# A change to a kernel

A Trainium2 kernel in Tile. Each change is traced through the code before it is run; then its result is given, and at the end why.

## The inputs

From the reference program:

~~~python
kernel_name = 'mk_decoder_preln_d1_seqx_r4_682b52'
~~~

The reference program's inputs, by name, type and shape:

~~~text
x: float32 [8, 512, 256]
ctx_1024: float32 [8, 64, 256]
mask_BxSxS2_if1: int32 [8, 512, 64]
L0_attn_w_qkv: float32 [768, 256]
L0_attn_w_out: float32 [256, 256]
L0_xattn_Wq: float32 [256, 256]
L0_xattn_bq: float32 [256]
L0_xattn_Wk: float32 [256, 256]
L0_xattn_bk: float32 [256]
L0_xattn_Wv: float32 [256, 256]
L0_xattn_bv: float32 [256]
L0_xattn_Wo: float32 [256, 256]
L0_xattn_bo: float32 [256]
L0_ffn_Wqkv: float32 [768, 256]
L0_ffn_bqkv: float32 [768]
L0_ffn_Wo: float32 [256, 256]
L0_ffn_bo: float32 [256]
L0_ffn_g1: float32 [256]
L0_ffn_be1: float32 [256]
L0_ffn_g2: float32 [256]
L0_ffn_be2: float32 [256]
L0_ffn_Wg: float32 [8, 256]
L0_ffn_W1: float32 [8, 256, 1024]
L0_ffn_b1: float32 [8, 1024]
L0_ffn_W2: float32 [8, 1024, 256]
L0_ffn_b2: float32 [8, 256]
~~~

## The kernel

This version passes the check below. Parts that the changes do not touch are left out, as marked.

~~~python
# ... lines 1 to 10 stand in the diff
PSUM = bass.MemoryType.PSUM
B, S, D = 8, 512, 256
P = 128
NC = S // P
H, HD = 16, 16
NKC = 64
PRE = 16
FH, FHD = 4, 64
E, DF = 8, 1024
NFC = DF // P
GP = P // B
NG = 4
NBLK = S // (GP * NG)
EPS = 1e-5
NEG = -1e30
NGRP = S // GP
NT = (B * S + E * (P - 1)) // P
ROW = 2 * D + 1
# ... lines 29 to 43 stand in the diff
    nc.sync.dma_start(cst, a["consts"])
    ident = cst[:, C_ID : C_ID + P]
    blk = cst[:, C_BM : C_BM + P]
    mask_e = cst[:, C_MISC : C_MISC + 1]
    mask_o = cst[:, C_MISC + 1 : C_MISC + 2]
    upto_q = const.tile([P, P], I32, name="upto_q")
    nc.vector.tensor_copy(upto_q, cst[:, C_TRI : C_TRI + P])
    upto_k = cst[:, C_TRI + P : C_TRI + 2 * P]
    nhalf = const.tile([P, NG], F32, name="nhalf")
# ... lines 53 to 58 left out
        t = pool.tile([P, n], F32, name="col_" + name)
        nc.sync.dma_start(t, ap.rearrange("(c p) -> p c", p=P), allow_slow_non_contiguous=True)
        return t
    def weights(pool, name):
        n = a[name].shape[1]
# ... lines 64 to 85 stand in the diff
                nc.vector.tensor_copy(dst[:, hf, :], ps.rearrange("p i t -> p (i t)"))
            else:
                nc.scalar.copy(dst[:, hf, :], ps.rearrange("p i t -> p (i t)"))
    def project(ps, w, o0, xT):
        for k in range(2):
            nc.tensor.matmul(ps, w[:, k, o0 : o0 + P], xT[:, k, :], start=k == 0, stop=k == 1)
    def project_rows(ps, w, o0, xT, t0):
        for k in range(2):
            nc.tensor.matmul(
                ps, xT[:, k, t0 : t0 + P], w[:, k, o0 : o0 + D], start=k == 0, stop=k == 1
# ... lines 96 to 116 stand in the diff
        xwo = weights(wp, "xwo")
        xbk = col(wp, a["xbk"], 2, "xbk")
# ... lines 119 to 135 stand in the diff
                for k in range(2):
                    nc.tensor.matmul(
                        ps[r * 64 : (r + 1) * 64, :D],
                        ctxT[:, k, b * NKC : (b + 1) * NKC],
                        xwv[:, k, :],
# ... lines 141 to 143 left out
            for r in range(2):
                rows = slice(r * 64, (r + 1) * 64)
                nc.vector.tensor_tensor(
                    vc[rows, b, :, r * HD : (r + 1) * HD],
                    ps[rows, :D].rearrange("p (j d) -> p j d", d=2 * HD)[:, :, r * HD : (r + 1) * HD],
                    xbv[rows].rearrange("p (j d) -> p j d", d=2 * HD)[:, :, r * HD : (r + 1) * HD],
                    ALU.add,
                )
        vzs = []
# ... lines 153 to 171 stand in the diff
                ps = ps_m.tile([P, 2, D], F32, tag="m")
                for i in range(2):
                    project_rows(ps[:, i, :], wqkv, 2 * D, xT, (2 * c2 + i) * P)
# ... lines 175 to 184 stand in the diff
                    nc.tensor.matmul(
                        ps[:, hf, :],
                        cst[:PRE, C_REP : C_REP + P],
                        vz[:PRE, 0, r, hf * P : (hf + 1) * P],
                        start=r == 0,
                        stop=r == 1,
                    )
                nc.vector.tensor_tensor(
                    kg[:, hf, :].rearrange("p (j r k) -> p j r k", r=2, k=PRE),
                    kz[:, hf, :, :PRE].unsqueeze(1).to_broadcast([P, 4, 2, PRE]),
                    blk.rearrange("p (j r k) -> p j r k", r=2, k=PRE),
                    ALU.mult,
                )
# ... lines 198 to 228 stand in the diff
            for jj in range(2):
                s4 = s[:, 4 * jj : 4 * jj + 4, :P].rearrange("p (j r) k -> p j r k", r=2)
                if c == 0:
                    nc.vector.tensor_tensor(
                        s4,
                        ps[jj][:, :, :, 0, :],
                        cst[:, C_CUR : C_CUR + P].unsqueeze(1).unsqueeze(1).to_broadcast([P, 2, 2, P]),
                        ALU.add,
                    )
                else:
                    nc.scalar.copy(s4, ps[jj][:, :, :, 0, :])
                    nc.vector.copy_predicated(
                        s4,
                        upto_q.unsqueeze(1).unsqueeze(1).to_broadcast([P, 2, 2, P]),
# ... lines 243 to 256 stand in the diff
                    s[:PRE, :, :PRE],
                    s[:PRE, :, :PRE],
                    cst[:PRE, C_CUR : C_CUR + PRE].unsqueeze(1).to_broadcast([PRE, 8, PRE]),
                    ALU.add,
# ... lines 261 to 266 stand in the diff
                    s[:, h, :nk],
                    s[:, h, :nk],
                    AF.Exp,
# ... lines 270 to 284 stand in the diff
                    nc.vector.tensor_copy(pT[:, hs, :], pt)
                else:
                    nc.scalar.copy(pT[:, hs, :], pt)
                if c:
                    nc.gpsimd.tensor_tensor(
                        pc[:, hs, :],
                        pT[:, hs, :],
# ... lines 292 to 423 stand in the diff
    fbqkv = col(wp, a["fbqkv"][: 2 * D], 4, "fbqkv")
    fbv = wp.tile([P, D], F32, name="fbv")
    nc.sync.dma_start(fbv, a["fbqkv"][2 * D :].partition_broadcast(P))
    fbo = row_bcast(wp, "fbo")
    g1, be1, g2, be2 = (row_bcast(wp, n) for n in ("g1", "be1", "g2", "be2"))
    wg = weights(wp, "wg")
    w2 = wp.tile([P, E, NFC, D], F32, name="w2")
    for e in range(E):
        nc.gpsimd.dma_start(w2[:, e], a["W2"][e].rearrange("(c p) d -> p c d", p=P))
    fx = ctx.enter_context(tc.tile_pool(name="fx", bufs=2))
    fs = ctx.enter_context(tc.tile_pool(name="fs", bufs=2))
    fh = ctx.enter_context(tc.tile_pool(name="fh", bufs=10))
    ws = ctx.enter_context(tc.tile_pool(name="ws", bufs=3))
    mo = ctx.enter_context(tc.tile_pool(name="mo", bufs=2))
    tb = []
    for i in range(3):
        tb.append(wp.tile([P, ROW], F32, name=f"tb{i}"))
        nc.gpsimd.memset(tb[i], 0.0)
    ones = wp.tile([P, P], F32, name="ones")
    nc.gpsimd.memset(ones, 1.0)
    seen = wp.tile([P, E], F32, name="seen0")
    nc.gpsimd.memset(seen, 0.0)
    def over_tiles(row):
        return row.unsqueeze(1).to_broadcast([P, NG, D])
    for n in range(NBLK):
        x2 = fx.tile([P, NG, D], F32, tag="x2", name=f"x2_{n}")
        for g in range(NG):
            p0 = (n * NG + g) * GP
            nc.sync.dma_start(x2[:, g, :], x2d[:, p0 : p0 + GP, :])
        yr = fx.tile([P, NG, ROW], F32, tag="y", name=f"y_{n}")
# ... lines 454 to 460 stand in the diff
            ps = ps_f.tile([P, 512], F32, tag="a")
            project(ps, fwqkv, hf * P, xT)
            t = fh.tile([P, 512], F32, tag="h")
            nc.vector.tensor_scalar(t, ps, fbqkv[:, hf : hf + 1], 0.125, ALU.add, ALU.mult)
            qT.append(t)
            ps = ps_f.tile([P, 512], F32, tag="a")
            project(ps, fwqkv, D + hf * P, xT)
            t = fh.tile([P, 512], F32, tag="h")
            nc.scalar.activation(t, ps, AF.Identity, bias=fbqkv[:, 2 + hf : 3 + hf])
            kT.append(t)
        vs = []
        for gg in range(NG // 2):
            ps = ps_m.tile([P, 2, D], F32, tag="m")
            for i in range(2):
                project_rows(ps[:, i, :], fwqkv, 2 * D, xT, (2 * gg + i) * P)
            t = fh.tile([P, 2, D], F32, tag="h")
            nc.vector.tensor_tensor(t, ps, fbv.unsqueeze(1).to_broadcast([P, 2, D]), ALU.add)
            vs.append(t)
        for g in range(NG):
            t0 = g * P
            s = fs.tile([P, FH, P], F32, tag="s")
            s4 = s.rearrange("p (f r) t -> p f r t", r=2)
            for r in range(2):
                rows = slice(64 * r, 64 * r + 64)
                ps = ps_f.tile([P, 2, P], F32, tag="a")
                for hf in range(2):
                    nc.tensor.matmul(
                        ps[:, hf, :],
                        qT[hf][rows, t0 : t0 + P],
                        kT[hf][rows, t0 : t0 + P],
# ... lines 491 to 493 left out
                nc.vector.tensor_tensor(
                    s4[:, :, r, :],
                    ps,
                    cst[:, C_FM : C_FM + P].unsqueeze(1).to_broadcast([P, 2, P]),
                    ALU.add,
                )
            nm = small.tile([P, FH], F32, tag="fnm")
            nc.vector.tensor_reduce(nm, s, AX.X, ALU.max, negate=True)
            sm = small.tile([P, FH], F32, tag="fsm")
            for h in range(FH):
                nc.scalar.activation(
                    s[:, h, :], s[:, h, :], AF.Exp, bias=nm[:, h : h + 1], accum_out=sm[:, h : h + 1]
# ... lines 506 to 512 stand in the diff
            nc.scalar.copy(pT, pt)
            av = ps_m.tile([P, 2, P], F32, tag="m")
            for h in range(FH):
                hf, r = divmod(h, 2)
                nc.tensor.matmul(
                    av[64 * r : 64 * r + 64, hf, :],
                    vs[g // 2][:, g % 2, h * FHD : (h + 1) * FHD],
                    pT[:, h, :],
# ... lines 521 to 523 left out
            oT = fs.tile([P, 2, P], F32, tag="oT")
            nc.vector.tensor_copy(oT, av)
            ps = ps_m.tile([P, D], F32, tag="m")
            project_rows(ps, fwo, 0, oT, 0)
            nc.vector.tensor_tensor(y[:, g, :], ps, y[:, g, :], ALU.add)
        layernorm(y, y)
        nc.gpsimd.tensor_tensor(y, y, over_tiles(g1), ALU.mult)
        nc.gpsimd.tensor_tensor(y, y, over_tiles(be1), ALU.add)
        nc.gpsimd.tensor_tensor(yr[:, :, D : 2 * D], x2, over_tiles(be2), ALU.add)
        nc.vector.tensor_copy(
# ... lines 534 to 540 stand in the diff
                nc.tensor.matmul(
                    ps[:, g, :], yT[:, k, g * P : (g + 1) * P], wg[:, k, :], start=k == 0, stop=k == 1
                )
        lg = small.tile([P, NG, E], F32, tag="lg")
        nc.vector.tensor_copy(lg, ps)
        top = small.tile([P, NG], F32, tag="top")
        mk = small.tile([P, NG, E], F32, tag="emk")
        for i in range(2):
            nc.vector.tensor_reduce(top, lg, AX.X, ALU.max)
            nc.vector.tensor_tensor(
                mk, lg, top.unsqueeze(2).to_broadcast([P, NG, E]), ALU.is_equal
            )
# ... lines 553 to 559 stand in the diff
            )
            nc.tensor.matmul(pr[:, g, :], ones, seen, start=False, stop=True)
            nseen = small.tile([P, E], F32, tag="seen", name=f"seen{n}_{g}")
            nc.vector.tensor_tensor(nseen, seen, mk[:, g, :], ALU.add)
            seen = nseen
        rk = small.tile([P, NG, E], F32, tag="rk")
        nc.vector.tensor_tensor(
            rk, pr, cst[:, C_E4 : C_E4 + E].unsqueeze(1).to_broadcast([P, NG, E]), ALU.add
        )
        nc.vector.tensor_tensor(rk, rk, mk, ALU.mult)
        slot = small.tile([P, NG], F32, tag="slot")
        nc.vector.tensor_reduce(slot, rk, AX.X, ALU.add)
        sloti = small.tile([P, NG], I32, tag="sloti")
        nc.vector.tensor_copy(sloti, slot)
        for g in range(NG):
            nc.gpsimd.indirect_dma_start(
                out=rows_d,
                out_offset=bass.IndirectOffsetOnAxis(ap=sloti[:, g : g + 1], axis=0),
# ... lines 578 to 584 stand in the diff
    def by_pairs(n, m, name):
        return wp.tile([P, n, m], F32, name=name)
    t8 = by_pairs(E, NGRP, "t8")
    nc.vector.tensor_tensor(
        t8,
        cnt.unsqueeze(2).to_broadcast([P, E, NGRP]),
        cst[:, C_128 : C_128 + NGRP].unsqueeze(1).to_broadcast([P, E, NGRP]),
        ALU.is_gt,
    )
    nt = wp.tile([P, E], F32, name="nt")
    nc.vector.tensor_reduce(nt, t8, AX.X, ALU.add)
    sc = by_pairs(E, E, "sc")
    nc.vector.tensor_tensor(
        sc,
        nt.unsqueeze(1).to_broadcast([P, E, E]),
        cst[:, C_SCAN : C_SCAN + E * E].rearrange("p (a b) -> p a b", b=E),
        ALU.mult,
    )
    first = wp.tile([P, E], F32, name="first")
    nc.vector.tensor_reduce(first, sc, AX.X, ALU.add)
    last = wp.tile([P, E], F32, name="last")
    nc.vector.tensor_tensor(last, first, nt, ALU.add)
    tiles = cst[:, C_TILE : C_TILE + NT].unsqueeze(2).to_broadcast([P, NT, E])
    own = by_pairs(NT, E, "own")
    nc.vector.tensor_tensor(own, tiles, first.unsqueeze(1).to_broadcast([P, NT, E]), ALU.is_ge)
# ... lines 610 to 630 left out
    nc.vector.tensor_tensor(tmp8, own, off.unsqueeze(1).to_broadcast([P, NT, E]), ALU.mult)
    src = wp.tile([P, NT], F32, name="src")
    nc.vector.tensor_reduce(src, tmp8, AX.X, ALU.add)
    nc.vector.tensor_tensor(src, src, pos, ALU.add)
    nc.vector.tensor_tensor(src, src, void, ALU.add)
    srci = wp.tile([P, NT], I32, name="srci")
    nc.vector.tensor_copy(srci, src)
    for i in range(NT):
# ... lines 639 to 645 left out
        nc.sync.dma_start(
            b2, a["b2"][bass.ds(e_sp, 1)].to_broadcast([P, D])
        )
        t = tb[i % len(tb)]
        nc.gpsimd.indirect_dma_start(
            out=t.bitcast(I32),
            out_offset=None,
            in_=rows_d,
            in_offset=bass.IndirectOffsetOnAxis(ap=srci[:, i : i + 1], axis=0),
            bounds_check=E * B * S - 1,
            oob_is_err=False,
# ... lines 657 to 663 stand in the diff
        nc.vector.tensor_copy(tT, pt)
        h = mo.tile([P, NFC, P], F32, tag="h")
        for f4 in range(2):
            ps = ps_f.tile([P, 4, P], F32, tag="a")
# ... lines 668 to 673 left out
            for j in range(4):
# ... lines 675 to 677 left out
                else:
                    nc.vector.tensor_scalar(h[:, f, :], ps[:, j, :], b1[:, f : f + 1], 0.0, ALU.add, ALU.max)
        ps = ps_m.tile([P, D], F32, tag="m")
# ... lines 681 to 685 left out
        nc.gpsimd.tensor_tensor(r, t[:, :D], b2, ALU.add)
        nc.vector.tensor_tensor(r, ps, r, ALU.add)
# ... lines 688 to 697 left out
        nc.gpsimd.indirect_dma_start(
# ... lines 699 to 702 left out
            bounds_check=B * S - 1,
            oob_is_err=False,
        )
def _constants():
    import numpy as np
    i = np.arange(P)
    c = np.zeros((P, C_N), np.float32)
    c[:, C_ID : C_ID + P] = np.eye(P)
    far = np.float32(NEG)
    cur = np.where(i[None, :] <= i[:, None], 0, far)
# ... lines 713 to 716 left out
    c[:, C_BM : C_BM + P] = i[:, None] // HD == i[None, :] // HD
    c[:, C_FM : C_FM + P] = np.where(i[:, None] % GP == i[None, :] % GP, 0, far)
    c[:PRE, C_REP : C_REP + P] = i[:PRE, None] == i[None, :] % PRE
    c[:, C_REV : C_REV + E] = np.arange(E, 0, -1)
    c[:, C_LT : C_LT + P] = i[:, None] < i[None, :]
    c[:, C_TOK : C_TOK + NGRP] = (i // GP * S + i % GP)[:, None] + GP * np.arange(NGRP)
    c[:, C_POS : C_POS + NT] = i[:, None] + P * np.arange(NT)
    c[:, C_TILE : C_TILE + NT] = np.arange(NT)
# ... lines 725 to 730 stand in the diff
def build(nc, arrays):
    args = {
        name: nc.dram_tensor(f"in_{name}", v.shape, mybir.dt.from_np(v.dtype), kind="ExternalInput").ap()
        for name, v in arrays.items()
    }
    out = nc.dram_tensor("out_0", (B, S, D), F32, kind="ExternalOutput").ap()
    with tile.TileContext(nc) as tc:
        decoder_kernel(tc, args, out)
def layout(i):
    import numpy as np
    def t(name):
        return np.ascontiguousarray(np.asarray(i[name]).T)
    def v(name):
        return np.ascontiguousarray(np.asarray(i[name]))
    return {
# ... lines 746 to 751 stand in the diff
        "xwq": t("L0_xattn_Wq"),
        "xbq": v("L0_xattn_bq"),
        "xwk": t("L0_xattn_Wk"),
        "xbk": v("L0_xattn_bk"),
        "xwv": t("L0_xattn_Wv"),
        "xbv": v("L0_xattn_bv"),
        "xwo": t("L0_xattn_Wo"),
# ... lines 759 to 769 left out
        "b1": np.ascontiguousarray(v("L0_ffn_b1").reshape(E, NFC, P).transpose(0, 2, 1)),
# ... lines 771 to 773 left out
def kernel(**inputs):
    import concourse.bacc as bacc
    from concourse.bass_utils import run_bass_kernel_spmd
# ... lines 777 to 781 left out
~~~

## The check

Each version is built for the chip and then run in the instruction-level simulator with its race detector on. The run must end, and the outputs must be finite and agree with the reference within bounds. A version can fail by a data race, a semaphore race, a deadlock, NaN or inf, wrong values, a read of memory that it has not written, or a refusal by the build. The simulator fills memory that was never written with NaN and refuses most reads of bytes that still belong to an earlier tile. Tile gives a tile its slot at its first write; tiles of one tag take their slots in the order in which the code first writes them, while other ready work may be reordered; a deadlock over slots is found when the kernel is built.

## Change 1, to the kernel above

~~~diff
--- before.py
+++ after.py
@@ -1,10 +1,11 @@
-from contextlib import ExitStack
+from contextlib import ExitStack, contextmanager
 import concourse.bass as bass
 import concourse.tile as tile
 from concourse import mybir
 from concourse._compat import with_exitstack
 F32 = mybir.dt.float32
 I32 = mybir.dt.int32
+BF16 = mybir.dt.bfloat16
 AF = mybir.ActivationFunctionType
 ALU = mybir.AluOpType
 AX = mybir.AxisListType
@@ -29,15 +30,42 @@
 FAR = 1 << 20
 C_ID, C_CUR, C_TRI, C_BM, C_FM, C_REP, C_REV, C_MISC = (0, 128, 256, 512, 768, 896, 1024, 1032)
 C_LT, C_TOK, C_POS, C_TILE, C_128, C_SCAN, C_E4 = (1036, 1164, 1196, 1236, 1276, 1308, 1372)
-C_N = 1380
+C_H32, C_OF32, C_SELX = (1380, 1636, 1892)
+C_N = 2148
+@contextmanager
+def in_order(tc):
+    traced = tc.nc.cur_bb.bb.instructions
+    before = len(traced)
+    yield
+    et = mybir.EngineType
+    last = {et.PE: None, et.DVE: None, et.Activation: None, et.Pool: None}
+    for i in list(traced)[before:]:
+        if i.engine in last:
+            if last[i.engine] is not None:
+                tc.add_manual_dep(
+                    i,
+                    last[i.engine].name,
+                    mybir.DependencyInfo(mybir.DependencyClass.NoSync, mybir.DependencyReason.DATA),
+                    reason="in_order",
+                )
+            last[i.engine] = i
+def in_steps(works):
+    step = 0
+    works = sorted(works, key=lambda w: w[0])
+    active = []
+    while works or active:
+        while works and works[0][0] <= step:
+            active.insert(0, works.pop(0)[1])
+        for w in list(active):
+            if next(w, StopIteration) is StopIteration:
+                active.remove(w)
+        step += 1
 @with_exitstack
 def decoder_kernel(ctx: ExitStack, tc: tile.TileContext, a: dict, out: bass.AP):
     nc = tc.nc
     dram = ctx.enter_context(tc.tile_pool(name="dram", bufs=1, space=bass.MemoryType.DRAM))
     const = ctx.enter_context(tc.tile_pool(name="const", bufs=1))
     small = ctx.enter_context(tc.tile_pool(name="small", bufs=4))
-    ps_t = ctx.enter_context(tc.tile_pool(name="ps_t", bufs=2, space=PSUM))
-    ps_m = ctx.enter_context(tc.tile_pool(name="ps_m", bufs=2, space=PSUM))
     x2d = dram.tile([B, S, D], F32, name="x2d")
     rows_d = dram.tile([E * B * S, ROW], I32, name="rows_d")
     cst = const.tile([P, C_N], F32, name="cst")
@@ -64,22 +92,23 @@
         t = pool.tile([P, 2, n], F32, name="w_" + name)
         nc.sync.dma_start(t, a[name].rearrange("(k p) o -> p k o", p=P))
         return t
-    def layernorm(dst, src):
+    def layernorm(dst, src, engine=nc.vector):
         st = small.tile([P, NG, 6], F32, tag="st")
         mv = small.tile([P, NG, 2], F32, tag="mv")
         rs = small.tile([P, NG], F32, tag="rs")
         for i in range(NG):
             nc.vector.bn_stats(st[:, i, :], src[:, i, :])
+        for i in range(NG):
             nc.vector.bn_aggr(mv[:, i, :], st[:, i, :])
         nc.vector.tensor_scalar(rs, mv[:, :, 1], EPS, None, ALU.add)
         nc.gpsimd.tensor_tensor(rs, rs, nhalf, ALU.pow)
         for i in range(NG):
-            nc.vector.tensor_scalar(
+            engine.tensor_scalar(
                 dst[:, i, :], src[:, i, :], mv[:, i, 0:1], rs[:, i : i + 1], ALU.subtract, ALU.mult
             )
-    def transposed(dst, src):
+    def transposed(dst, src, pool):
         for hf in range(2):
-            ps = ps_t.tile([P, NG, P], F32, tag="tr")
+            ps = pool.tile([P, NG, P], F32, tag="m")
             for i in range(NG):
                 nc.tensor.transpose(ps[:, i, :], src[:, i, hf * P : (hf + 1) * P], ident)
             if hf == 0:
@@ -96,21 +125,15 @@
             )
     with ExitStack() as p1:
         ps_a = p1.enter_context(tc.tile_pool(name="ps_a", bufs=2, space=PSUM))
+        ps_m = p1.enter_context(tc.tile_pool(name="ps_m", bufs=4, space=PSUM))
         wp = p1.enter_context(tc.tile_pool(name="wp1", bufs=1))
         act = p1.enter_context(tc.tile_pool(name="act", bufs=2))
-        xact = p1.enter_context(tc.tile_pool(name="xact", bufs=1))
-        sp = p1.enter_context(tc.tile_pool(name="sp", bufs=3))
-        ptp = p1.enter_context(tc.tile_pool(name="ptp", bufs=3))
+        one = p1.enter_context(tc.tile_pool(name="one", bufs=1))
+        sp = p1.enter_context(tc.tile_pool(name="sp", bufs=4))
+        ptp = p1.enter_context(tc.tile_pool(name="ptp", bufs=2))
         tmp = p1.enter_context(tc.tile_pool(name="tmp", bufs=4))
-        def load_x(b):
-            xb = act.tile([P, NC, D], F32, tag="xb", name=f"xb{b}")
-            nc.sync.dma_start(xb, a["x"][b].rearrange("(c p) d -> p c d", p=P))
-            return xb
-        x_next = load_x(0)
         wqkv = weights(wp, "wqkv")
         wout = weights(wp, "wout")
-        ctxT = wp.tile([P, 2, B * NKC], F32, name="ctxT")
-        nc.sync.dma_start(ctxT, a["ctxT"].rearrange("(k p) t -> p k t", p=P))
         xwk = weights(wp, "xwk")
         xwv = weights(wp, "xwv")
         xwq = weights(wp, "xwq")
@@ -119,17 +142,39 @@
         xbq = col(wp, a["xbq"], 2, "xbq")
         xbv = row_bcast(wp, "xbv")
         xbo = row_bcast(wp, "xbo")
-        def project2(w, o0, xT):
-            ps = ps_a.tile([P, 2, 512], F32, tag="a")
-            for hf in range(2):
-                project(ps[:, hf, :], w, o0 + hf * P, xT)
-            return ps
-        kc = wp.tile([P, 2, B * NKC], F32, name="kc")
-        ps = project2(xwk, 0, ctxT)
-        for hf in range(2):
-            nc.vector.tensor_scalar(kc[:, hf, :], ps[:, hf, :], xbk[:, hf : hf + 1], None, ALU.add)
+        ident_b = wp.tile([P, P], BF16, name="ident_b")
+        nc.vector.tensor_copy(ident_b, ident)
+        twice_b = wp.tile([NKC, 2, NKC], BF16, name="twice_b")
+        nc.vector.tensor_copy(
+            twice_b, cst[:NKC, C_ID : C_ID + NKC].unsqueeze(1).to_broadcast([NKC, 2, NKC])
+        )
+        selx_b = wp.tile([P, 2, P], BF16, name="selx_b")
+        nc.vector.tensor_copy(
+            selx_b, cst[:, C_SELX : C_SELX + 2 * P].rearrange("p (f k) -> p f k", f=2)
+        )
+        nxs = []
+        for i in range(2):
+            nxs.append(wp.tile([P, 2, 4, 32], BF16, name=f"nx{i}"))
+            nc.gpsimd.memset(nxs[i], 0.0)
+        heads32 = cst[:, C_H32 : C_H32 + 8 * 32].rearrange("p (j h) -> p j h", j=8)
+        of32 = cst[:, C_OF32 : C_OF32 + 2 * P].rearrange("p (f d) -> p f d", f=2)
+        kc = wp.tile([P, 2, B, 2, NKC], F32, name="kc")
         vc = wp.tile([P, B, H // 2, 2 * HD], F32, name="vc")
         nc.gpsimd.memset(vc, 0.0)
+        ctxT = one.tile([P, 2, B * NKC], F32, tag="xT", name="ctxT")
+        nc.sync.dma_start(ctxT, a["ctxT"].rearrange("(k p) t -> p k t", p=P))
+        for hf in range(2):
+            ps = ps_m.tile([P, 512], F32, tag="m")
+            project(ps, xwk, hf * P, ctxT)
+            for r, mask in enumerate((mask_e, mask_o)):
+                nc.vector.tensor_scalar(
+                    kc[:, hf, :, r, :],
+                    ps.rearrange("p (b k) -> p b k", k=NKC),
+                    xbk[:, hf : hf + 1],
+                    mask,
+                    ALU.add,
+                    ALU.mult,
+                )
         for b in range(B):
             ps = ps_m.tile([P, 512], F32, tag="m")
             for r in range(2):
@@ -153,19 +198,33 @@
         for i in range(2):
             vzs.append(wp.tile([P, NC, 2, D], F32, name=f"vz{i}"))
             nc.gpsimd.memset(vzs[i], 0.0)
-        def self_attention(b, xb):
-            xn = act.tile([P, NC, D], F32, tag="xn", name=f"xn{b}")
-            layernorm(xn, xb)
-            xT = act.tile([P, 2, S], F32, tag="xT", name=f"xT{b}")
-            transposed(xT, xn)
-            qT = act.tile([P, 2, S], F32, tag="qT", name=f"qT{b}")
-            nc.scalar.activation(qT, project2(wqkv, 0, xT), AF.Copy, scale=0.25)
-            kz = act.tile([P, 2, 2, S], F32, tag="kz", name=f"kz{b}")
-            ps = project2(wqkv, D, xT)
-            nc.vector.tensor_scalar(kz[:, :, 0, :], ps, mask_e, None, ALU.mult)
-            nc.scalar.activation(kz[:, :, 1, :], ps, AF.Copy, scale=mask_o)
-            vz = vzs[b % 2]
-            dz = act.tile([P, NC - 1, 2, D], F32, tag="dz", name=f"dz{b}")
+        rows = [slice(32 * j, 32 * j + 32) for j in range(4)]
+        state = [{} for _ in range(B)]
+        def self_projections(b):
+            t = state[b]
+            t["x"] = xb = act.tile([P, NC, D], F32, tag="xb", bufs=3, name=f"xb{b}")
+            nc.sync.dma_start(xb, a["x"][b].rearrange("(c p) d -> p c d", p=P))
+            yield
+            xn = one.tile([P, NC, D], F32, tag="xn", name=f"xn{b}")
+            layernorm(xn, xb, nc.gpsimd)
+            yield
+            xT = one.tile([P, 2, S], F32, tag="xT", name=f"xT{b}")
+            transposed(xT, xn, ps_m)
+            yield
+            t["q"] = qT = act.tile([P, 2, S], F32, tag="qT", name=f"qT{b}")
+            for hf in range(2):
+                ps = ps_m.tile([P, 512], F32, tag="m")
+                project(ps, wqkv, hf * P, xT)
+                nc.scalar.activation(qT[:, hf, :], ps, AF.Copy, scale=0.25)
+            yield
+            t["k"] = kz = act.tile([P, 2, 2, S], F32, tag="kz", name=f"kz{b}")
+            for hf in range(2):
+                ps = ps_m.tile([P, 512], F32, tag="m")
+                project(ps, wqkv, D + hf * P, xT)
+                nc.vector.tensor_scalar(kz[:, hf, 0, :], ps, mask_e, None, ALU.mult)
+                nc.scalar.activation(kz[:, hf, 1, :], ps, AF.Copy, scale=mask_o)
+            yield
+            t["v"] = vz = vzs[b % 2]
             def of_heads(t, r):
                 return t.rearrange("p c (j r d) -> p c j r d", r=2, d=HD)[:, :, :, r, :]
             for c2 in range(NC // 2):
@@ -175,10 +234,12 @@
                 vc2 = vz[:, 2 * c2 : 2 * c2 + 2]
                 nc.vector.tensor_copy(of_heads(vc2[:, :, 0, :], 0), of_heads(ps, 0))
                 nc.scalar.copy(of_heads(vc2[:, :, 1, :], 1), of_heads(ps, 1))
+            yield
+            t["dv"] = dz = act.tile([P, NC - 1, 2, D], F32, tag="dz", name=f"dz{b}")
             for c in range(1, NC):
                 nc.gpsimd.tensor_tensor(dz[:, c - 1], vz[:, c], vz[:, c - 1], ALU.subtract)
-            kg = act.tile([P, 2, P], F32, tag="kg", name=f"kg{b}")
-            vg = act.tile([P, 2, P], F32, tag="vg", name=f"vg{b}")
+            t["kg"] = kg = act.tile([P, 2, P], F32, tag="kg", name=f"kg{b}")
+            t["vg"] = vg = act.tile([P, 2, P], F32, tag="vg", name=f"vg{b}")
             ps = ps_m.tile([P, 2, P], F32, tag="m")
             for hf in range(2):
                 for r in range(2):
@@ -198,31 +259,43 @@
             nc.vector.tensor_tensor(
                 vg, ps, blk.unsqueeze(1).to_broadcast([P, 2, P]), ALU.mult
             )
-            oT = act.tile([P, 2, S], F32, tag="oT", name=f"oT{b}")
-            for c in range(NC):
-                for hf in range(2):
-                    self_heads(b, c, hf, qT, kz, vz, dz, kg, vg, oT)
+            t["o"] = act.tile([P, 2, S], F32, tag="oT", name=f"oT{b}")
+        def add_output(b, w, oT):
+            xb = state[b]["x"]
             for c2 in range(NC // 2):
                 ps = ps_m.tile([P, 2, D], F32, tag="m")
                 for i in range(2):
-                    project_rows(ps[:, i, :], wout, 0, oT, (2 * c2 + i) * P)
+                    project_rows(ps[:, i, :], w, 0, oT, (2 * c2 + i) * P)
                 sl = xb[:, 2 * c2 : 2 * c2 + 2, :]
                 nc.vector.tensor_tensor(sl, ps, sl, ALU.add)
-        def self_heads(b, c, hf, qT, kz, vz, dz, kg, vg, oT):
+        def self_output(b):
+            add_output(b, wout, state[b]["o"])
+            yield
+        def self_heads(b, c, hf):
+            t = state[b]
+            qT, kz, vz, dz, kg, vg, oT = (t[k] for k in ("q", "k", "v", "dv", "kg", "vg", "o"))
             q0 = c * P
             nk = P if c == 0 else P + PRE
             s = sp.tile([P, 8, P + PRE], F32, tag="s")
-            rows = [slice(32 * j, 32 * j + 32) for j in range(4)]
             nw = 1 if c == 0 else 2
             ps = []
             for jj in range(2):
-                t = ps_a.tile([P, 2, 512], F32, tag="a", name=f"sc{jj}")
-                ps.append(t[:, :, : 2 * nw * P].rearrange("p j (r w k) -> p j r w k", r=2, w=nw))
+                tl = ps_a.tile([P, 2, 512], F32, tag="a", name=f"sc{jj}")
+                ps.append(tl[:, :, : 2 * nw * P].rearrange("p j (r w k) -> p j r w k", r=2, w=nw))
             for j in range(4):
                 nc.tensor.matmul(
                     ps[j // 2][:, j % 2].rearrange("p r w k -> p r (w k)"),
                     qT[rows[j], hf, q0 : q0 + P],
                     kz[rows[j], hf, :, q0 + P - nw * P : q0 + P],
+                    start=True,
+                    stop=True,
+                )
+            if c > 0:
+                pq = ps_m.tile([P, 8, PRE], F32, tag="m", name="pq")
+                nc.tensor.matmul(
+                    pq.rearrange("p h k -> p (h k)"),
+                    qT[:, hf, q0 : q0 + P],
+                    kg[:, hf, :],
                     start=True,
                     stop=True,
                 )
@@ -243,14 +316,6 @@
                         ps[jj][:, :, :, 1, :],
                     )
             if c > 0:
-                pq = ps_m.tile([P, 8, PRE], F32, tag="m", name="pq")
-                nc.tensor.matmul(
-                    pq.rearrange("p h k -> p (h k)"),
-                    qT[:, hf, q0 : q0 + P],
-                    kg[:, hf, :],
-                    start=True,
-                    stop=True,
-                )
                 nc.scalar.copy(s[:, :, P:], pq)
             if c == 1:
                 nc.gpsimd.tensor_tensor(
@@ -261,6 +326,7 @@
                 )
             nm = tmp.tile([P, 8], F32, tag="nm")
             nc.vector.tensor_reduce(nm, s[:, :, :nk], AX.X, ALU.max, negate=True)
+            yield
             sm = tmp.tile([P, 8], F32, tag="sm")
             for h in range(8):
                 nc.scalar.activation(
@@ -270,15 +336,17 @@
                     bias=nm[:, h : h + 1],
                     accum_out=sm[:, h : h + 1],
                 )
+            yield
+            if c:
+                sg = tmp.tile([P, 8, PRE], F32, tag="sg")
+                nc.gpsimd.tensor_copy(sg, s[:, :, P:])
             rc = tmp.tile([P, 8], F32, tag="rc")
             nc.vector.reciprocal(rc, sm)
-            rx = tmp.tile([P, 8, HD], F32, tag="rx")
-            nc.gpsimd.tensor_copy(rx, rc.unsqueeze(2).to_broadcast([P, 8, HD]))
             pT = ptp.tile([P, 8, P], F32, tag="pT")
             pc = ptp.tile([P, 8, P], F32, tag="pc", name="pc") if c else pT
             for jj in range(2):
                 hs = slice(4 * jj, 4 * jj + 4)
-                pt = ps_t.tile([P, 4, P], F32, tag="tr")
+                pt = ps_m.tile([P, 4, P], F32, tag="m", name="pt")
                 for h in range(4):
                     nc.tensor.transpose(pt[:, h, :], s[:, 4 * jj + h, :P], ident)
                 if jj == 0:
@@ -292,132 +360,202 @@
                         upto_k.unsqueeze(1).to_broadcast([P, 4, P]),
                         ALU.mult,
                     )
-            av = ps_m.tile([P, P], F32, tag="m", name="av")
+            rx = tmp.tile([P, 8, HD], F32, tag="rx")
+            nc.gpsimd.tensor_copy(rx, rc.unsqueeze(2).to_broadcast([P, 8, HD]))
             if c:
-                pg = ps_t.tile([P, P], F32, tag="tr")
-                sg = tmp.tile([P, 8, PRE], F32, tag="sg")
-                nc.gpsimd.tensor_copy(sg, s[:, :, P:])
+                pg = ps_m.tile([P, P], F32, tag="m", name="pg")
                 nc.tensor.transpose(pg, sg.rearrange("p h k -> p (h k)"), ident)
                 pgT = tmp.tile([P, P], F32, tag="pgT")
                 nc.vector.tensor_copy(pgT, pg)
+            yield
+            ar = ps_m.tile([P, 2, P], F32, tag="m", name="ar")
+            av = ar[:, 0, :]
+            if c:
                 nc.tensor.matmul(av, vg[:, hf, :], pgT, start=True, stop=False, skip_group_check=True)
             terms = [(vz[:, c], pT)] if c == 0 else [(vz[:, c - 1], pT), (dz[:, c - 1], pc)]
-            for t, (v, p) in enumerate(terms):
+            for i, (v, p) in enumerate(terms):
                 for r in range(2):
                     for j in range(4):
                         cols = hf * P + 32 * j
                         nc.tensor.matmul(
-                            av[32 * j : 32 * j + 32, :],
+                            av[rows[j], :],
                             v[:, r, cols : cols + 32],
                             p[:, 2 * j + r, :],
                             start=c == 0 and r == 0,
-                            stop=t == len(terms) - 1 and r == 1,
+                            stop=i == len(terms) - 1 and r == 1,
                             skip_group_check=True,
                         )
-            rT = ps_t.tile([P, P], F32, tag="tr")
-            nc.tensor.matmul(rT, rx.rearrange("p h d -> p (h d)"), ident, start=True, stop=True)
-            rTs = tmp.tile([P, P], F32, tag="rTs")
-            nc.scalar.copy(rTs, rT)
-            nc.vector.tensor_tensor(oT[:, hf, q0 : q0 + P], av, rTs, ALU.mult)
-        def context_attention(b, xb):
-            xn = act.tile([P, NC, D], F32, tag="xn", name=f"yn{b}")
-            layernorm(xn, xb)
-            xT = act.tile([P, 2, S], F32, tag="xT", name=f"yT{b}")
-            transposed(xT, xn)
+            nc.tensor.matmul(
+                ar[:, 1, :], rx.rearrange("p h d -> p (h d)"), ident, start=True, stop=True,
+                skip_group_check=True,
+            )
+            rT = tmp.tile([P, P], F32, tag="rT")
+            nc.scalar.copy(rT, ar[:, 1, :])
+            yield
+            nc.vector.tensor_tensor(oT[:, hf, q0 : q0 + P], av, rT, ALU.mult)
+        def context_start(b):
+            t = state[b]
+            xb = t["x"]
+            mi = one.tile([P, NC, NKC], I32, tag="mi", name=f"mi{b}")
+            nc.sync.dma_start(mi, a["mask"][b].rearrange("(c p) k -> p c k", p=P))
+            t["mq"] = mq = one.tile([P, NC, NKC], BF16, tag="mq", name=f"mq{b}")
+            nc.gpsimd.tensor_scalar(mq, mi, 0.0, NEG, ALU.is_equal, ALU.mult)
+            mj = one.tile([NKC, S], I32, tag="mj", name=f"mj{b}")
+            nc.sync.dma_start(mj, a["maskT"][b])
+            t["mk"] = mk = one.tile([NKC, S], BF16, tag="mk", name=f"mk{b}")
+            nc.gpsimd.tensor_scalar(mk, mj, 0.0, NEG, ALU.is_equal, ALU.mult)
+            xn = one.tile([P, NC, D], F32, tag="xn", name=f"yn{b}")
+            layernorm(xn, xb, nc.gpsimd)
             nc.gpsimd.tensor_tensor(xb, xb, xbo.unsqueeze(1).to_broadcast([P, NC, D]), ALU.add)
-            qe = xact.tile([P, 2, S], F32, tag="qe", name=f"xqe{b}")
-            qo = xact.tile([P, 2, S], F32, tag="qo", name=f"xqo{b}")
-            qT = xact.tile([P, 2, S], F32, tag="xqT", name=f"xqT{b}")
-            ps = project2(xwq, 0, xT)
+            yield
+            xT = one.tile([P, 2, S], F32, tag="xT", name=f"yT{b}")
+            transposed(xT, xn, ps_m)
+            yield
+            t["xq"] = qT = one.tile([P, 2, S], F32, tag="xqT", name=f"xqT{b}")
             for hf in range(2):
+                ps = ps_m.tile([P, 512], F32, tag="m")
+                project(ps, xwq, hf * P, xT)
                 nc.vector.tensor_scalar(
-                    qT[:, hf, :], ps[:, hf, :], xbq[:, hf : hf + 1], 0.25, ALU.add, ALU.mult
-                )
-                nc.gpsimd.tensor_scalar(qe[:, hf, :], qT[:, hf, :], mask_e, None, ALU.mult)
-                nc.gpsimd.tensor_scalar(qo[:, hf, :], qT[:, hf, :], mask_o, None, ALU.mult)
-            mi = xact.tile([P, NC, NKC], I32, tag="mi", name=f"mi{b}")
-            nc.sync.dma_start(mi, a["mask"][b].rearrange("(c p) k -> p c k", p=P))
-            mk = xact.tile([P, NC, NKC], F32, tag="mk", name=f"mk{b}")
-            nc.vector.tensor_scalar(mk, mi, 0.0, None, ALU.not_equal)
-            mb = xact.tile([P, NC, NKC], F32, tag="mb", name=f"mb{b}")
-            nc.vector.tensor_scalar(mb, mk, -1.0, 1e9, ALU.add, ALU.mult)
-            oT = act.tile([P, 2, S], F32, tag="oT", name=f"xoT{b}")
-            for c in range(NC):
-                q0 = c * P
-                s = sp.tile([P, H, NKC], F32, tag="xs", bufs=2)
-                s5 = s.rearrange("p (f j r) k -> p f j r k", f=2, j=4)
-                for jj in range(2):
-                    ps2 = ps_a.tile([P, 2, 512], F32, tag="a")
-                    for j in (2 * jj, 2 * jj + 1):
-                        rows = slice(32 * j, 32 * j + 32)
-                        ps = ps2[:, j % 2, : 4 * NKC].rearrange("p (f r k) -> p f r k", f=2, r=2)
-                        for hf in range(2):
-                            for r, q in enumerate((qe, qo)):
-                                nc.tensor.matmul(
-                                    ps[:, hf, r, :],
-                                    q[rows, hf, q0 : q0 + P],
-                                    kc[rows, hf, b * NKC : (b + 1) * NKC],
-                                    start=True,
-                                    stop=True,
-                                )
-                        for hf in range(2):
-                            nc.vector.tensor_tensor(
-                                s5[:, hf, j],
-                                ps[:, hf],
-                                mk[:, c, :].unsqueeze(1).to_broadcast([P, 2, NKC]),
-                                ALU.mult,
-                            )
-                nc.gpsimd.tensor_tensor(
-                    s, s, mb[:, c, :].unsqueeze(1).to_broadcast([P, H, NKC]), ALU.add
-                )
-                mx = tmp.tile([P, H], F32, tag="mx")
-                nc.vector.tensor_reduce(mx, s, AX.X, ALU.max)
-                nc.gpsimd.tensor_tensor(
-                    s, s, mx.unsqueeze(2).to_broadcast([P, H, NKC]), ALU.subtract
-                )
-                nc.scalar.activation(s, s, AF.Exp)
-                sm = tmp.tile([P, H], F32, tag="xsm")
-                nc.vector.tensor_reduce(sm, s, AX.X, ALU.add)
-                nc.vector.reciprocal(sm, sm)
-                nc.gpsimd.tensor_tensor(
-                    s, s, sm.unsqueeze(2).to_broadcast([P, H, NKC]), ALU.mult
-                )
-                av = ps_m.tile([P, 2, P], F32, tag="m")
+                    qT[:, hf, :], ps, xbq[:, hf : hf + 1], 0.25, ALU.add, ALU.mult
+                )
+            t["mT"] = one.tile([P, S], BF16, tag="mT", name=f"mT{b}")
+            t["xp"] = {}
+        def context_maxima(b, cc):
+            t = state[b]
+            qT = t["xq"]
+            ps = [ps_a.tile([P, 2, 2, 4, NKC], F32, tag="a", name=f"xq{jj}") for jj in range(2)]
+            for i in range(2):
                 for hf in range(2):
-                    pt = ps_t.tile([P, 4, P], F32, tag="tr")
-                    for j in range(4):
-                        h = hf * 8 + 2 * j
-                        nc.tensor.transpose(
-                            pt[:, j, :], s[:, h : h + 2, :].rearrange("p r k -> p (r k)"), ident
-                        )
-                    pT = ptp.tile([P, 4, P], F32, tag="xpT")
-                    if hf == 0:
-                        nc.vector.tensor_copy(pT, pt)
-                    else:
-                        nc.scalar.copy(pT, pt)
                     for j in range(4):
                         nc.tensor.matmul(
-                            av[32 * j : 32 * j + 32, hf, :],
-                            vc[:, b, hf * 4 + j, :],
-                            pT[:, j, :],
-                            start=True,
-                            stop=True,
+                            ps[j // 2][:, j % 2, i, 2 * hf : 2 * hf + 2, :],
+                            qT[rows[j], hf, (2 * cc + i) * P : (2 * cc + i + 1) * P],
+                            kc[rows[j], hf, b],
+                            start=i == hf == 0,
+                            stop=False,
+                            skip_group_check=True,
                         )
-                nc.scalar.copy(oT[:, :, q0 : q0 + P], av)
-            for c2 in range(NC // 2):
-                ps = ps_m.tile([P, 2, D], F32, tag="m")
+            for j in range(4):
                 for i in range(2):
-                    project_rows(ps[:, i, :], xwo, 0, oT, (2 * c2 + i) * P)
-                sl = xb[:, 2 * c2 : 2 * c2 + 2, :]
-                nc.vector.tensor_tensor(sl, ps, sl, ALU.add)
+                    nc.tensor.matmul(
+                        ps[j // 2][:, j % 2, i],
+                        ident_b,
+                        t["mq"][:, 2 * cc + i, :].unsqueeze(1).to_broadcast([P, 4, NKC]),
+                        start=False,
+                        stop=i == 1,
+                        skip_group_check=True,
+                    )
+            nm = tmp.tile([P, 4, 2, 4], F32, tag="xnm")
+            for jj in range(2):
+                nc.vector.tensor_reduce(
+                    nm[:, 2 * jj : 2 * jj + 2], ps[jj], AX.X, ALU.max, negate=True
+                )
+            nx = nxs[cc]
+            nmv = nm.rearrange("p j i x -> p i j x")
+            nc.vector.tensor_copy(nx[:, :, :, 0:8:2], nmv)
+            nc.vector.tensor_tensor(nx[:, :, :, 1:8:2], nmv, nx[:, :, :, 0:8:2], ALU.subtract)
+            yield
+            pm = ps_m.tile([P, 2, P], BF16, tag="m", name="pm")
+            for i in range(2):
+                nc.tensor.transpose(pm[:, i, :], nx[:, i].rearrange("p j x -> p (j x)"), ident_b)
+            nc.scalar.copy(
+                t["mT"][:, 2 * cc * P : 2 * (cc + 1) * P], pm.rearrange("p i q -> p (i q)")
+            )
+        def context_scores(b, hf):
+            t = state[b]
+            qT = t["xq"]
+            ps = [ps_a.tile([P, 2, S], F32, tag="a", name=f"xk{jj}") for jj in range(2)]
+            for j in range(4):
+                nc.tensor.matmul(
+                    ps[j // 2][:, j % 2],
+                    kc[rows[j], hf, b].rearrange("p r k -> p (r k)"),
+                    qT[rows[j], hf, :],
+                    start=True,
+                    stop=False,
+                )
+            for j in range(4):
+                nc.tensor.matmul(
+                    ps[j // 2][:, j % 2],
+                    twice_b.rearrange("p r k -> p (r k)"),
+                    t["mk"],
+                    start=False,
+                    stop=False,
+                )
+            for j in range(4):
+                nc.tensor.matmul(
+                    ps[j // 2][:, j % 2],
+                    selx_b[rows[j], hf, :],
+                    t["mT"][rows[j], :],
+                    start=False,
+                    stop=True,
+                )
+            for jj in range(2):
+                p = ptp.tile([P, 2, S], F32, tag="xp", bufs=4, name="xp")
+                nc.scalar.activation(p, ps[jj], AF.Exp)
+                t["xp"][hf, jj] = p
+            yield
+        def context_end(b):
+            t = state[b]
+            oT = one.tile([P, 2, S], F32, tag="xoT", name=f"xoT{b}")
+            den = ps_m.tile([P, P], F32, tag="m", name="den")
+            for hf in range(2):
+                av = ps_m.tile([P, S], F32, tag="m", name="xav")
+                for j in range(4):
+                    nc.tensor.matmul(
+                        av[rows[j], :],
+                        vc[:, b, 4 * hf + j, :],
+                        t["xp"][hf, j // 2][:, j % 2, :],
+                        start=True,
+                        stop=True,
+                        skip_group_check=True,
+                    )
+                nc.scalar.copy(oT[:, hf, :], av)
+            for hf in range(2):
+                for j in range(4):
+                    for c in range(NC):
+                        nc.tensor.matmul(
+                            den[rows[c], :],
+                            heads32[:, 4 * hf + j, :],
+                            t["xp"][hf, j // 2][:, j % 2, c * P : (c + 1) * P],
+                            start=hf == j == 0,
+                            stop=hf == 1 and j == 3,
+                            skip_group_check=True,
+                        )
+            rd = tmp.tile([P, P], F32, tag="rd", bufs=2)
+            nc.vector.reciprocal(rd, den)
+            yield
+            for hf in range(2):
+                ps = ps_m.tile([P, S], F32, tag="m")
+                for c in range(NC):
+                    nc.tensor.matmul(
+                        ps[:, c * P : (c + 1) * P],
+                        of32[rows[c], hf, :],
+                        rd[rows[c], :],
+                        start=True,
+                        stop=True,
+                        skip_group_check=True,
+                    )
+                nc.vector.tensor_tensor(oT[:, hf, :], ps, oT[:, hf, :], ALU.mult)
+            yield
+            add_output(b, xwo, oT)
+            nc.sync.dma_start(x2d[b].rearrange("(c p) d -> p c d", p=P), t["x"])
+        works = []
         for b in range(B):
-            xb = x_next
-            if b + 1 < B:
-                x_next = load_x(b + 1)
-            self_attention(b, xb)
-            context_attention(b, xb)
-            nc.sync.dma_start(x2d[b].rearrange("(c p) d -> p c d", p=P), xb)
+            s0 = 12 * b + 8
+            works.append((s0 - 8, self_projections(b)))
+            for u, at in enumerate((0, 1, 2, 3, 4, 5, 6, 9)):
+                works.append((s0 + at, self_heads(b, u // 2, u % 2)))
+            works.append((s0 + 14, self_output(b)))
+            works.append((s0 + 15, context_start(b)))
+            works.append((s0 + 19, context_maxima(b, 0)))
+            works.append((s0 + 20, context_maxima(b, 1)))
+            works.append((s0 + 22, context_scores(b, 0)))
+            works.append((s0 + 23, context_scores(b, 1)))
+            works.append((s0 + 24, context_end(b)))
+        with in_order(tc):
+            in_steps(works)
     ps_f = ctx.enter_context(tc.tile_pool(name="ps_f", bufs=4, space=PSUM))
+    ps_m = ctx.enter_context(tc.tile_pool(name="ps_m2", bufs=4, space=PSUM))
     wp = ctx.enter_context(tc.tile_pool(name="wp2", bufs=1))
     fwqkv = weights(wp, "fwqkv")
     fwo = weights(wp, "fwo")
@@ -454,7 +592,7 @@
         y = yr[:, :, :D]
         layernorm(y, x2)
         xT = fx.tile([P, 2, 512], F32, tag="xT", name=f"fxT_{n}")
-        transposed(xT, y)
+        transposed(xT, y, ps_m)
         nc.gpsimd.tensor_tensor(y, y, over_tiles(fbo), ALU.add)
         qT, kT = [], []
         for hf in range(2):
@@ -506,7 +644,7 @@
                 )
             nc.vector.reciprocal(sm, sm)
             nc.gpsimd.tensor_tensor(s, s, sm.unsqueeze(2).to_broadcast([P, FH, P]), ALU.mult)
-            pt = ps_t.tile([P, FH, P], F32, tag="tr")
+            pt = ps_m.tile([P, FH, P], F32, tag="m")
             for h in range(FH):
                 nc.tensor.transpose(pt[:, h, :], s[:, h, :], ident)
             pT = fs.tile([P, FH, P], F32, tag="pT")
@@ -534,7 +672,7 @@
             yr[:, :, 2 * D], cst[:, C_TOK + n * NG : C_TOK + (n + 1) * NG]
         )
         yT = fx.tile([P, 2, 512], F32, tag="xT", name=f"fyT_{n}")
-        transposed(yT, y)
+        transposed(yT, y, ps_m)
         ps = ps_m.tile([P, NG, E], F32, tag="m")
         for g in range(NG):
             for k in range(2):
@@ -553,7 +691,7 @@
             if i == 0:
                 rev = cst[:, C_REV : C_REV + E].unsqueeze(1).to_broadcast([P, NG, E])
                 nc.vector.tensor_tensor(lg, mk, rev, ALU.mult)
-        pr = ps_t.tile([P, NG, E], F32, tag="tr")
+        pr = ps_m.tile([P, NG, E], F32, tag="m")
         for g in range(NG):
             nc.tensor.matmul(
                 pr[:, g, :], cst[:, C_LT : C_LT + P], mk[:, g, :], start=True, stop=False
@@ -578,7 +716,7 @@
                 in_=yr[:, g, :].bitcast(I32),
                 in_offset=None,
             )
-    pn = ps_t.tile([P, E], F32, tag="tr")
+    pn = ps_m.tile([P, E], F32, tag="m")
     nc.tensor.matmul(pn, ones, seen, start=True, stop=True)
     cnt = wp.tile([P, E], F32, name="cnt")
     nc.vector.tensor_copy(cnt, pn)
@@ -657,7 +795,7 @@
         )
         to = small.tile([P, 1], I32, tag="to")
         nc.vector.tensor_tensor(to, t[:, 2 * D : 2 * D + 1], void[:, i : i + 1], ALU.add)
-        pt = ps_t.tile([P, 2, P], F32, tag="tr")
+        pt = ps_m.tile([P, 2, P], F32, tag="m")
         for k in range(2):
             nc.tensor.transpose(pt[:, k, :], t[:, k * P : (k + 1) * P], ident)
         tT = mo.tile([P, 2, P], F32, tag="tT")
@@ -725,6 +863,15 @@
     c[:, C_128 : C_128 + NGRP] = P * np.arange(NGRP)
     c[:, C_SCAN : C_SCAN + E * E] = (np.arange(E)[None, :] < np.arange(E)[:, None]).reshape(-1)
     c[:, C_E4 : C_E4 + E] = B * S * np.arange(E)
+    h32 = np.arange(32) % H
+    for j in range(H // 2):
+        c[:, C_H32 + 32 * j : C_H32 + 32 * (j + 1)] = h32[None, :] == 2 * j + i[:, None] // NKC
+    for hf in range(2):
+        c[:, C_OF32 + hf * P : C_OF32 + (hf + 1) * P] = i[:, None] % 32 == hf * 8 + i[None, :] // HD
+    for hf in range(2):
+        c[:, C_SELX + hf * P : C_SELX + (hf + 1) * P] = (
+            i[:, None] % 32 // 2 == 2 * hf + i[None, :] // NKC
+        )
     c[:, C_MISC] = i // HD % 2 == 0
     c[:, C_MISC + 1] = i // HD % 2 == 1
     return c
@@ -746,6 +893,7 @@
         "consts": _constants(),
         "x": v("x"),
         "mask": v("mask_BxSxS2_if1"),
+        "maskT": np.ascontiguousarray(v("mask_BxSxS2_if1").transpose(0, 2, 1)),
         "ctxT": np.ascontiguousarray(v("ctx_1024").reshape(B * NKC, D).T),
         "wqkv": t("L0_attn_w_qkv"),
         "wout": t("L0_attn_w_out"),
~~~

### Trace

1. The hunks in order.
- Imports and constants: `contextmanager`, `BF16`, three constant regions, `C_N` 2148.
- `in_order` adds same-engine NoSync edges; `in_steps` interleaves generators.
- PSUM pools: `ps_t` goes; phase 1 has `ps_a` (2 x 2 banks) and `ps_m` (4 banks); phase 2 has `ps_f` 4 and `ps_m2` 4.
- `layernorm` takes an engine; `transposed` takes a pool and tag "m".
- Phase 1 tiles: `one`, `sp` 4, `ptp` 2, `ident_b`, `twice_b`, `selx_b`, `nxs`, and `kc` as `[P, 2, B, 2, NKC]` with masked halves.
- Self attention is split into generators; `ar` holds `av` and the reciprocals.
- Context attention is rewritten: `context_start`, `context_maxima`, `context_scores`, `context_end`.
- Phase 2 tags move from "tr" to "m". `_constants` and `maskT` are extended.

2. PSUM space. `ps_a` tiles are 2*512*4 = 4096 bytes, 2 banks, times 2 = 4. `ps_m` is 4. Total 8. Phase 2 is 4 + 4 = 8, after `p1` closes. This fits.

3. SBUF, bytes per partition, small tiles rounded to 32.
- Const: 8608 (`cst`, 8592 rounded to 32) + 512 + 32 = 9152. `small`, all tags of both phases: 864*4 = 3456.
- `wp1`: weights 16384, columns 64, bias rows 2048, bf16 tiles 2048, `kc` 8192, `vc` 8192, `vz` 16384 = 53312.
- `act`: 12288 + 8192 + 16384 + 12288 + 4096 + 8192 = 61440. `one`: 22016. `sp`: 4608*4 = 18432. `ptp`: 16384 + 16384 = 32768. `tmp`: 2272*4 + 1024 = 10112.
- Sum 210688 against about 208 KiB. Left: about 2,100. Phase 1 fits, narrowly.

4. Constants. `C_H32` 1380 + 256 = 1636; +256 = 1892; +256 = 2148 = `C_N`. The regions are disjoint and filled before `return c`.

5. Step schedule. `s0 = 12b + 8`. Projections run at 12b..12b+6 and heads start at 12b+8. The last head starts at `s0 + 9` and writes `oT` at `s0 + 13`; `self_output` is at 14. `context_start` runs 15 to 17, maxima 19 to 21, scores 22 and 23, end 24 to 26. Each dictionary key is set before use. `xb` lives from 12b to 12b+34, and the fourth allocation is at 12b+36, so three buffers serve.

6. Could `one` tags cross? `yn` is written at 12b+23 and read at 12b+24; `xn` of b+2 comes at 12b+25. `yT` is read last at 12b+25; `xT` of b+2 is written at 12b+26. `mq`, `mk` and `xqT` end by 12b+31, before the next at 12b+35. No slot is wanted before its last reader has been traced.

7. Could `ps_m` deadlock under the fixed engine order? New work runs first: at step T come `pq` (T), two `pt` and `pg` (T-2), `ar` (T-3), and only then the read of the older `ar` (T-4). A strict rotation over four slots would ask for the old `ar`'s slot at `pg`. Slots come from the pool of free ones, and `pq` and `pt` are freed by earlier copies. At most two `ar` tiles are held. `context_end` adds `den` and one `xav`; the second `xav` follows the scalar copy of the first. No cycle shows. `ps_a` tiles are never held across a yield. The four `xp` slots hold exactly one batch entry's tiles.

8. Written bits in `ar`. With c=0, `start=c == 0 and r == 0` clears quadrant j before its columns; r=1 adds. With c>0, `vg` starts the bank. The later `ar[:, 1, :]` with `start=True` clears bits, not data, after the `av` group has ended. Values stand.

9. `context_maxima`. Bank (j//2, j%2) gets (i,hf) = (0,0) with start. (0,1), (1,0) and (1,1) meet clear bits and overwrite; the mask matmul then adds. `nm` is [j,i,x] with x = 2hf+r; `nmv` permutes to [i,j,x]. `nx` columns 0,2,4,6 hold the high parts and 1,3,5,7 the residues; the rest was zeroed by `memset`. Transposing puts them at partition 32j+2x(+1). `selx_b` selects `i % 32 // 2 == 2hf + m//64`, so both parts are summed. The bf16 transpose fills aligned pairs into `pm`, a bf16 tile.

10. Fully masked rows: scores plus bf16(-1e30) equal that value in fp32, the negated maximum is exact in the high part, and the sum is 0. Exp gives 1 and a uniform row, as -1e9 did before. For other rows the small bf16 residue cancels in the division. Finite.

11. Denominators. `heads32` gives head (m%16) at den row 32c+m. `of32[rows[c], hf, m]` picks head 8hf+m//16. `xav` row 32j+16r+d belongs to head 8hf+2j+r, the same. Values agree.

12. Row tiles. In self scores and in the first matmuls of maxima and `context_scores`, `rows[j]` writes `ps[j // 2][:, j % 2]`, one bank per row tile. In `context_end` the broadcast reads:
`ps = ps_m.tile([P, S], F32, tag="m")`, `ps[:, c * P : (c + 1) * P]`, `of32[rows[c], hf, :]`, `rd[rows[c], :]`.
`[P, 512]` F32 is exactly one bank. c=0 uses array rows 0-31, c=1 rows 32-63, c=2 rows 64-95, c=3 rows 96-127. All four write all 128 output partitions of that bank, columns 0-127, 128-255, 256-383, 384-511, back to back.

13. Does anything separate them? `in_order` adds only NoSync edges on PE, which is queue order. The Trainium skill (TensorE, Part 3) states that MATMULs on different row groups run concurrently, starts about 4 ns apart. The PSUM page states that different row tiles may not access one bank at the same time, that software must synchronise them, and that such writes raise `PSUM_COLLISION` or give wrong sums. Disjoint columns do not help, since the bank and quadrant are shared. Tile orders two TensorE writes by queue only, which does not cover row tiles. `skip_group_check=True` concerns groups, not this. The suspicion stays open as a fault, met 16 times (8 batches, 2 halves).

14. Does the same occur elsewhere? `xav` and `den` use K=128 and column tiles, which is allowed. `context_scores` mixes `rows[j]`, then `twice_b` on rows 0-63, then `rows[j]` in one bank. For j=2 and 3 the row sets are disjoint, though other matmuls stand between. That is a weaker instance of the same kind.

15. Weighing. Space, slots, layout and arithmetic close. The fault left is the four row tiles writing one bank in `context_end`, ordered only by the PE queue and present on every schedule. Whether the detector models row tile overlap is the uncertainty. The forecast is a bank conflict reported as a race, with a pass next if the detector treats PE writes as serial.

Verdict before the run: it fails with a data race (chance of passing: 45 in 100).

### Result

The version failed with a data race.

~~~text
PsumBankConflict: PSUM bank conflict (core 0): PE WRITE(ps_1772) and the earlier PE WRITE(ps_1772) both use PSUM bank 5, partitions 0-31, and nothing orders them: the earlier instruction is PE instruction #769 and engine PE is only synchronized with PE instructions through #746. PSUM collision: two Tensor Engine matmuls from different row tiles (stationary operands at SBUF partitions 0 and 32, tiling mode 32x128) write the same PSUM bank quadrant (partitions 0-127 and 0-127) without ordering. The PE array runs different row tiles of one tiling mode concurrently; on trn2 this is NRT error 1004 (PSUM_COLLISION) at 4 or more fp32 columns per matmul and silently wrong sums at 1-2 columns.
Prior Instruction I-1773 :  PE Matmult wait:S[Activation_49]>=224 out=[dt.float32@ps_1772_set:[[512, 128], [1, 128]]] in=[dt.float32@rd_1729_set:[[128, 32], [1, 128]], dt.float32@cst_65_set+1636:[[2148, 32], [1, 128]]] start_tensor_calc=True stop_tensor_calc=True tile_size=(32, 128) tile_position=(0, 0) 
Current Instruction I-1774 :  PE Matmult out=[dt.float32@ps_1772_set+128:[[512, 128], [1, 128]]] in=[dt.float32@rd_1729_set+4096:[[128, 32], [1, 128]], dt.float32@cst_65_set+70372:[[2148, 32], [1, 128]]] start_tensor_calc=True stop_tensor_calc=True tile_size=(32, 128) tile_position=(32, 0) 
~~~

## Trying a fix

Steps 12 and 13 found it: I-1773 and I-1774 are the `c` = 0 and `c` = 1 broadcasts in `context_end`, row tiles (0, 0) and (32, 0), writing `ps_1772` at columns 0 and 128 of bank 5. Each row tile needs its own bank.

~~~diff
--- before.py
+++ after.py
@@ -525,9 +525,9 @@
             nc.vector.reciprocal(rd, den)
             yield
+            ps = [ps_a.tile([P, 2, S], F32, tag="a", name=f"xr{cc}") for cc in range(2)]
             for hf in range(2):
-                ps = ps_m.tile([P, S], F32, tag="m")
                 for c in range(NC):
                     nc.tensor.matmul(
-                        ps[:, c * P : (c + 1) * P],
+                        ps[c // 2][:, c % 2, hf * P : (hf + 1) * P],
                         of32[rows[c], hf, :],
                         rd[rows[c], :],
@@ -536,5 +536,12 @@
                         skip_group_check=True,
                     )
-                nc.vector.tensor_tensor(oT[:, hf, :], ps, oT[:, hf, :], ALU.mult)
+            for cc in range(2):
+                o4 = oT[:, :, 2 * cc * P : 2 * (cc + 1) * P].rearrange("p f (c q) -> p c f q", c=2)
+                nc.vector.tensor_tensor(
+                    o4,
+                    ps[cc][:, :, : 2 * P].rearrange("p c (f q) -> p c f q", f=2),
+                    o4,
+                    ALU.mult,
+                )
             yield
             add_output(b, xwo, oT)
~~~

Two `ps_a` tiles give four banks, and row tile `c` writes only bank `c`, its two halves at columns 0 and 128. Both tiles are filled and read without a `yield` between, so the two slots should come free in the fixed order, and no PSUM is added. The second `start=True` clears bits, not data. `context_scores` of the first batch ran before the message. The remaining risk is a later fault that this one hid. Chance of passing: 83 in 100.

The patched version passed the check.

The run confirms the cause and that no later fault stood behind it under this check; the patched version was not run on a chip. The patch cures the fault: each row tile keeps its own bank, in both halves. It gives up one `ps_m` tile per `hf` for both `ps_a` slots at once, so a later `ps_a` tile waits for the multiply that reads the slot it takes. The sentence "Each row tile needs its own bank" was too strict: a wait between the row tiles would also meet the rule. The printed code shows no other place to mend.

## Why change 1 failed

The rule stands in the message and on the Trainium skill's PSUM page: different row tiles of one tiling mode must not write one bank and quadrant unsynchronised. Before the change no such matmuls existed here: `s` was multiplied by the reciprocal sums in SBUF. A chip would be harmed: the page measured error 1004 at 4 or more columns, and these matmuls have 128 (this kernel on a chip: not run).

The trace in hindsight. The trace's verdict was right. Steps 12 and 13 decided it. The space sum recounts to 210688 bytes with about 2,100 left, and step 13's count of 16 occurrences (8 batches, 2 halves) holds.

Step 14 is overstated in "a weaker instance of the same kind". `twice_b` has 64 contraction rows against 32 for `rows[j]`, while the message and the measured rule concern row tiles "of one tiling mode". Those lines stand unchanged in the patched version, so the checker accepts them; that settles nothing about a chip.

Both the failing version and the patched version were built, and a deadlock over slots is found at the build, which bears out step 7's "No cycle shows" for this code. The result also settles step 15's doubt whether the detector models row tiles.

To carry over. When a change slices matmul operands at different 32-row starts, check that no two such row tiles of one tiling mode write the same PSUM bank and quadrant without a wait or an explicit drain between them; disjoint columns and PE queue order do not separate them.
